# Final combine and layer norm reworked: residual rows prefetched during the expert phase, an eight-slot software pipeline, normalisation moved to ScalarE

A Trainium2 kernel in raw Bass, reviewed for correctness before it was run.

## The reference

~~~python
import numpy as np
import jax
import jax.numpy as jnp
def _softmax(x, axis=-1):
    return jax.nn.softmax(x, axis=axis)
def _gelu(x):
    return jax.nn.gelu(x, approximate=True)
def _silu(x):
    return jax.nn.silu(x)
def _sigmoid(x):
    return jax.nn.sigmoid(x)
def _layernorm(x, axis=-1, eps=1e-05):
    m = jnp.mean(x, axis=axis, keepdims=True)
    v = jnp.var(x, axis=axis, keepdims=True)
    return (x - m) / jnp.sqrt(v + eps)
def _scatter_add(tgt, idx, src, axis=0):
    return tgt.at[idx].add(src)
def _segment_sum(src, seg, n):
    return jax.ops.segment_sum(src, seg, n)
kernel_name = 'mk_seq_postln_d1_jaxref_r4_f63afd'
def setup_inputs(seed: int=0):
    np.random.seed(seed)
    _w = jnp.asarray
    def _L0_attn_setup():
        import jax, jax.numpy as jnp
        import numpy as np
        import math
        D = 512
        H = 16
        KV = 4
        DH = D // H
        REP = H // KV
        LAMBDA_INIT = 0.8 - 0.6 * math.exp(-0.3 * 0)
        ROPE_BASE = 10000.0
        EPS = 1e-05
        def _rope(x, cos, sin):
            x1, x2 = (x[..., ::2], x[..., 1::2])
            c = cos[None, None]
            s = sin[None, None]
            o1 = x1 * c - x2 * s
            o2 = x1 * s + x2 * c
            return jnp.stack([o1, o2], axis=-1).reshape(x.shape)
        def _forward(x, Wq, Wk, Wv, Wo, lambda_q1, lambda_k1, lambda_q2, lambda_k2, gn_w, gn_b):
            B, T, _ = x.shape
            q = (x @ Wq).reshape(B, T, H, 2 * DH).transpose(0, 2, 1, 3)
            k = (x @ Wk).reshape(B, T, KV, 2 * DH).transpose(0, 2, 1, 3)
            v = (x @ Wv).reshape(B, T, KV, 2 * DH).transpose(0, 2, 1, 3)
            q1, q2 = (q[..., :DH], q[..., DH:])
            k1, k2 = (k[..., :DH], k[..., DH:])
            inv = 1.0 / ROPE_BASE ** (jnp.arange(0, DH, 2, dtype=jnp.float32) / DH)
            freqs = jnp.arange(T, dtype=jnp.float32)[:, None] * inv[None, :]
            cos, sin = (jnp.cos(freqs), jnp.sin(freqs))
            q1, q2 = (_rope(q1, cos, sin), _rope(q2, cos, sin))
            k1, k2 = (_rope(k1, cos, sin), _rope(k2, cos, sin))
            k1 = jnp.repeat(k1, REP, axis=1)
            k2 = jnp.repeat(k2, REP, axis=1)
            v = jnp.repeat(v, REP, axis=1)
            mask = jnp.triu(jnp.full((T, T), -jnp.inf, dtype=x.dtype), k=1)[None, None]
            scale = 1.0 / math.sqrt(DH)
            s1 = jnp.einsum('bhtd,bhsd->bhts', q1, k1) * scale + mask
            s2 = jnp.einsum('bhtd,bhsd->bhts', q2, k2) * scale + mask
            a1 = jax.nn.softmax(s1, axis=-1)
            a2 = jax.nn.softmax(s2, axis=-1)
            lam = jnp.exp(jnp.sum(lambda_q1 * lambda_k1)) - jnp.exp(jnp.sum(lambda_q2 * lambda_k2)) + LAMBDA_INIT
            diff = a1 - lam * a2
            out = jnp.einsum('bhts,bhsd->bhtd', diff, v)
            out = out.transpose(0, 2, 1, 3)
            mean = jnp.mean(out, axis=(1, 3), keepdims=True)
            var = jnp.var(out, axis=(1, 3), keepdims=True)
            out = (out - mean) * jax.lax.rsqrt(var + EPS)
            out = out * gn_w.reshape(1, 1, H, 2 * DH) + gn_b.reshape(1, 1, H, 2 * DH)
            out = out.reshape(B, T, 2 * H * DH) * (1.0 - LAMBDA_INIT)
            return out @ Wo
        key = jax.random.key(seed)
        ks = jax.random.split(key, 12)
        B, T = (1, 512)
        s = 0.02
        return {'x': jax.random.normal(ks[0], (B, T, D), jnp.float32), 'Wq': jax.random.normal(ks[1], (D, 2 * H * DH), jnp.float32) * s, 'Wk': jax.random.normal(ks[2], (D, 2 * KV * DH), jnp.float32) * s, 'Wv': jax.random.normal(ks[3], (D, 2 * KV * DH), jnp.float32) * s, 'Wo': jax.random.normal(ks[4], (2 * H * DH, D), jnp.float32) * s, 'lambda_q1': jax.random.normal(ks[5], (DH,), jnp.float32) * 0.1, 'lambda_k1': jax.random.normal(ks[6], (DH,), jnp.float32) * 0.1, 'lambda_q2': jax.random.normal(ks[7], (DH,), jnp.float32) * 0.1, 'lambda_k2': jax.random.normal(ks[8], (DH,), jnp.float32) * 0.1, 'gn_w': jnp.ones((2 * H * DH,), jnp.float32), 'gn_b': jnp.zeros((2 * H * DH,), jnp.float32)}
    _L0_attn_in = _L0_attn_setup()
    def _L0_ffn_setup():
        import jax, jax.numpy as jnp
        import numpy as np
        B, S, H = (4, 512, 512)
        I = 352
        E = 8
        K = 2
        key = jax.random.key(seed)
        ks = jax.random.split(key, 5)
        sc_h = 1.0 / np.sqrt(H)
        sc_i = 1.0 / np.sqrt(I)
        return {'hidden_states': jax.random.normal(ks[0], (B, S, H), dtype=jnp.float32), 'gate_w': jax.random.normal(ks[1], (E, H), dtype=jnp.float32) * sc_h, 'w_gate': jax.random.normal(ks[2], (E, H, I), dtype=jnp.float32) * sc_h, 'w_up': jax.random.normal(ks[3], (E, H, I), dtype=jnp.float32) * sc_h, 'w_down': jax.random.normal(ks[4], (E, I, H), dtype=jnp.float32) * sc_i}
    _L0_ffn_in = _L0_ffn_setup()
    _d = {'L0_attn_x': _L0_attn_in['x'], 'L0_attn_Wq': _L0_attn_in['Wq'], 'L0_attn_Wk': _L0_attn_in['Wk'], 'L0_attn_Wv': _L0_attn_in['Wv'], 'L0_attn_Wo': _L0_attn_in['Wo'], 'L0_attn_lambda_q1': _L0_attn_in['lambda_q1'], 'L0_attn_lambda_k1': _L0_attn_in['lambda_k1'], 'L0_attn_lambda_q2': _L0_attn_in['lambda_q2'], 'L0_attn_lambda_k2': _L0_attn_in['lambda_k2'], 'L0_attn_gn_w': _L0_attn_in['gn_w'], 'L0_attn_gn_b': _L0_attn_in['gn_b'], 'L0_ffn_gate_w': _L0_ffn_in['gate_w'], 'L0_ffn_w_gate': _L0_ffn_in['w_gate'], 'L0_ffn_w_up': _L0_ffn_in['w_up'], 'L0_ffn_w_down': _L0_ffn_in['w_down']}
    _x0 = _d['L0_attn_x']
    _d['L0_attn_x'] = jax.random.normal(jax.random.fold_in(jax.random.key(seed), 1), (8, 512, 512), dtype=_x0.dtype)
    del _x0
    return _d
def reference(L0_attn_x, L0_attn_Wq, L0_attn_Wk, L0_attn_Wv, L0_attn_Wo, L0_attn_lambda_q1, L0_attn_lambda_k1, L0_attn_lambda_q2, L0_attn_lambda_k2, L0_attn_gn_w, L0_attn_gn_b, L0_ffn_gate_w, L0_ffn_w_gate, L0_ffn_w_up, L0_ffn_w_down):
    def _L0_attn_ref(x, Wq, Wk, Wv, Wo, lambda_q1, lambda_k1, lambda_q2, lambda_k2, gn_w, gn_b):
        import jax, jax.numpy as jnp
        import numpy as np
        import math
        D = 512
        H = 16
        KV = 4
        DH = D // H
        REP = H // KV
        LAMBDA_INIT = 0.8 - 0.6 * math.exp(-0.3 * 0)
        ROPE_BASE = 10000.0
        EPS = 1e-05
        def _rope(x, cos, sin):
            x1, x2 = (x[..., ::2], x[..., 1::2])
            c = cos[None, None]
            s = sin[None, None]
            o1 = x1 * c - x2 * s
            o2 = x1 * s + x2 * c
            return jnp.stack([o1, o2], axis=-1).reshape(x.shape)
        def _forward(x, Wq, Wk, Wv, Wo, lambda_q1, lambda_k1, lambda_q2, lambda_k2, gn_w, gn_b):
            B, T, _ = x.shape
            q = (x @ Wq).reshape(B, T, H, 2 * DH).transpose(0, 2, 1, 3)
            k = (x @ Wk).reshape(B, T, KV, 2 * DH).transpose(0, 2, 1, 3)
            v = (x @ Wv).reshape(B, T, KV, 2 * DH).transpose(0, 2, 1, 3)
            q1, q2 = (q[..., :DH], q[..., DH:])
            k1, k2 = (k[..., :DH], k[..., DH:])
            inv = 1.0 / ROPE_BASE ** (jnp.arange(0, DH, 2, dtype=jnp.float32) / DH)
            freqs = jnp.arange(T, dtype=jnp.float32)[:, None] * inv[None, :]
            cos, sin = (jnp.cos(freqs), jnp.sin(freqs))
            q1, q2 = (_rope(q1, cos, sin), _rope(q2, cos, sin))
            k1, k2 = (_rope(k1, cos, sin), _rope(k2, cos, sin))
            k1 = jnp.repeat(k1, REP, axis=1)
            k2 = jnp.repeat(k2, REP, axis=1)
            v = jnp.repeat(v, REP, axis=1)
            mask = jnp.triu(jnp.full((T, T), -jnp.inf, dtype=x.dtype), k=1)[None, None]
            scale = 1.0 / math.sqrt(DH)
            s1 = jnp.einsum('bhtd,bhsd->bhts', q1, k1) * scale + mask
            s2 = jnp.einsum('bhtd,bhsd->bhts', q2, k2) * scale + mask
            a1 = jax.nn.softmax(s1, axis=-1)
            a2 = jax.nn.softmax(s2, axis=-1)
            lam = jnp.exp(jnp.sum(lambda_q1 * lambda_k1)) - jnp.exp(jnp.sum(lambda_q2 * lambda_k2)) + LAMBDA_INIT
            diff = a1 - lam * a2
            out = jnp.einsum('bhts,bhsd->bhtd', diff, v)
            out = out.transpose(0, 2, 1, 3)
            mean = jnp.mean(out, axis=(1, 3), keepdims=True)
            var = jnp.var(out, axis=(1, 3), keepdims=True)
            out = (out - mean) * jax.lax.rsqrt(var + EPS)
            out = out * gn_w.reshape(1, 1, H, 2 * DH) + gn_b.reshape(1, 1, H, 2 * DH)
            out = out.reshape(B, T, 2 * H * DH) * (1.0 - LAMBDA_INIT)
            return out @ Wo
        return _forward(x, Wq, Wk, Wv, Wo, lambda_q1, lambda_k1, lambda_q2, lambda_k2, gn_w, gn_b)
    def _L0_ffn_ref(hidden_states, gate_w, w_gate, w_up, w_down):
        import jax, jax.numpy as jnp
        import numpy as np
        B, S, H = (4, 512, 512)
        I = 352
        E = 8
        K = 2
        b, s, h = hidden_states.shape
        x = hidden_states.reshape(-1, h)
        router_logits = x @ gate_w.T
        routing_weights = jax.nn.softmax(router_logits, axis=-1)
        topk_w, topk_i = jax.lax.top_k(routing_weights, K)
        topk_w = topk_w / jnp.sum(topk_w, axis=-1, keepdims=True)
        out = jnp.zeros_like(x)
        for e in range(w_gate.shape[0]):
            w_e = jnp.sum(jnp.where(topk_i == e, topk_w, 0.0), axis=-1)
            gated = jax.nn.silu(x @ w_gate[e]) * (x @ w_up[e])
            out = out + w_e[:, None] * (gated @ w_down[e])
        return out.reshape(b, s, h)
    x = L0_attn_x
    x = _layernorm(x + _L0_attn_ref(x, L0_attn_Wq, L0_attn_Wk, L0_attn_Wv, L0_attn_Wo, L0_attn_lambda_q1, L0_attn_lambda_k1, L0_attn_lambda_q2, L0_attn_lambda_k2, L0_attn_gn_w, L0_attn_gn_b), axis=-1)
    x = _layernorm(x + _L0_ffn_ref(x, L0_ffn_gate_w, L0_ffn_w_gate, L0_ffn_w_up, L0_ffn_w_down), axis=-1)
    return x
_drawn_inputs = setup_inputs
def setup_inputs(seed=0):
    import zlib
    import numpy as np
    out = dict(_drawn_inputs(seed))
    spreads = {'L0_attn_gn_w': (1.0, 0.2), 'L0_attn_gn_b': (0.0, 0.1)}
    factors = {'L0_attn_lambda_k1': 3.094, 'L0_attn_lambda_q2': 3.78, 'L0_attn_lambda_k2': 8.0}
    for name, (base, spread) in spreads.items():
        noise = np.random.default_rng([zlib.crc32(name.encode()), seed]).standard_normal(out[name].shape)
        drawn = base * np.exp(spread * noise) if base else spread * noise
        out[name] = jnp.asarray(drawn.astype(out[name].dtype))
    for name, factor in factors.items():
        out[name] = (out[name] * factor).astype(out[name].dtype)
    return out
~~~

## The kernel before

This version passed the check below.

Parts that the change does not touch are left out, as marked.

~~~python
from contextlib import ExitStack
import math
import numpy as np
import concourse.bass as bass
from concourse import mybir
F32 = mybir.dt.float32
F32R = mybir.dt.float32r
BF16 = mybir.dt.bfloat16
I32 = mybir.dt.int32
U32 = mybir.dt.uint32
ALU = mybir.AluOpType
ACT = mybir.ActivationFunctionType
AX = mybir.AxisListType.X
P = 128
B, T, D = 8, 512, 512
H, KV, DH = 16, 4, 32
HD = 2 * DH
RK = H // KV
NT = T // P
DC = D // P
FC = H * HD // P
CQ = RK * HD + 2 * HD
NG = 2 * RK + 2
E, TOPK, I = 8, 2, 352
N = B * T
R = N + P
MT = (TOPK * N + E * (P - 1)) // P + 1
MT += MT % 2
IC = [(o, min(P, I - o)) for o in range(0, I, P)]
EPS = 1e-5
LAMBDA_INIT = 0.8 - 0.6 * math.exp(-0.3 * 0)
NEG = -3.0e38
UNITS = [(0, (0, 1)), (0, (2, 3)), (1, (0, 1)), (1, (2, 3))] + [(i, (h,)) for i in (2, 3) for h in range(RK)]
NU = len(UNITS)
UB = NU * KV
assert UB % 6 == 0
LAG_T, LAG_V = 3, 4
PREP = {0: [("proj", 0)], 2: [("proj", 1)], 3: [("stack", 0)], 4: [("proj", 2)], 5: [("stack", 1)], 6: [("proj", 3)],
        7: [("stack", 2), ("stack", 3)], 8: [("stack", 4), ("stack", 5)], 9: [("stack", 6), ("stack", 7)],
        10: [("stack", 8)], 11: [("stack", 9)]}
PREP_ORDER = [x for s in sorted(PREP) for x in PREP[s]]
PREP_N = len(PREP_ORDER)
PREP_LEAD = 2 * NT + NG
TAIL_PE = {c + 3: [("ctxT", c)] for c in range(FC)}
TAIL_PE[13] = [("gn", 0)]
OP0 = 20
for _i in range(NT):
    for _q in range(4):
# ... lines 49 to 55 left out
TAIL_ORDER = [("ctxT", c) for c in range(FC)] + [("gn", 0)] + [("oproj", i) for i in range(NT)] \
    + [("xT", i) for i in range(NT)] + [("logits", 0), ("rank", 0)]
TAIL_N = len(TAIL_ORDER)
def layer_kernel(nc, x, xT_d, wqkv_d, wo_d, lam_d, gnw_d, gnb_d, gate_d, wg_d, wu_d, wd_d,
                 rope_cos_d, rope_sin_d, ident_d, identb_d, maskb_d, tri_d, avg_d, small_d, plan_d, out):
    x1_dram = nc.dram_tensor("x1_rows", [N, D], F32, kind="Internal").ap()
    xs_dram = nc.dram_tensor("expert_in_rows", [E * R, D], F32, kind="Internal").ap()
    ys_dram = nc.dram_tensor("expert_out_rows", [MT * P, D], F32, kind="Internal").ap()
    wsplit_dram = nc.dram_tensor("wqkv_split", [P, KV, DC, 2, CQ], F32, kind="Internal").ap()
    with ExitStack() as keep:
        def sbk(name, shape, dt=F32):
            return keep.enter_context(nc.sbuf_tensor(name, shape, dt))
        ident = sbk("ident", [P, P])
        ones = sbk("ones", [P, P])
        slots = sbk("slots", [P, N // P, TOPK], U32)
        wts = sbk("wts", [P, N // P, TOPK])
        msum = sbk("msum", [P, E])
        exp_tab = sbk("exp_tab", [1, MT], I32)
        row_tab = sbk("row_tab", [1, MT], I32)
        out_slots = sbk("out_slots", [P, N // P, TOPK], U32)
        attention_block(nc, x, xT_d, wqkv_d, wo_d, lam_d, gnw_d, gnb_d, gate_d, rope_cos_d, rope_sin_d,
                        ident_d, identb_d, maskb_d, tri_d, avg_d, small_d, x1_dram, xs_dram, wsplit_dram,
                        ident, ones, slots, wts, msum)
        with ExitStack() as weights:
            wgu = weights.enter_context(nc.sbuf_tensor("wgu", [P, E * DC * 2 * I], F32))
            wd = weights.enter_context(nc.sbuf_tensor("wd", [P, E * len(IC) * D], F32))
            ew_in = [weights.enter_context(nc.semaphore(f"expert_w_in{e}")) for e in range(E)]
            wgu_v = wgu[:].rearrange("p (e c g i) -> p e c g i", e=E, c=DC, g=2)
            wd_v = wd[:].rearrange("p (e c d) -> p e c d", e=E, c=len(IC))
            def load_weights(sp, e):
                for g, w in enumerate((wg_d, wu_d)):
                    sp.dma_start(wgu_v[:, e, :, g, :], w[e].rearrange("(c p) i -> p c i", p=P)).then_inc(ew_in[e], 16)
                sp.dma_start(wd_v[:, e, 0:2, :], wd_d[e, 0:2 * P].rearrange("(c p) d -> p c d", p=P)).then_inc(ew_in[e], 16)
                sp.dma_start(wd_v[0:I - 2 * P, e, 2, :], wd_d[e, 2 * P:I]).then_inc(ew_in[e], 16)
            plan_block(nc, plan_d, load_weights, xs_dram, ones, msum, slots, out_slots,
                       exp_tab, row_tab)
            expert_block(nc, wgu, wd, ew_in, load_weights, xs_dram, ys_dram, ident, exp_tab, row_tab)
        combine_block(nc, x1_dram, ys_dram, out_slots, wts, out)
def attention_block(nc, x, xT_d, wqkv_d, wo_d, lam_d, gnw_d, gnb_d, gate_d, rope_cos_d, rope_sin_d,
                    ident_d, identb_d, maskb_d, tri_d, avg_d, small_d, x1_dram, xs_dram, wsplit_dram,
                    ident, ones, slots, wts, msum):
    with ExitStack() as ctx:
        def sb(name, shape, dt=F32):
            return ctx.enter_context(nc.sbuf_tensor(name, shape, dt))
        def pb(name, shape, dt=F32):
            return ctx.enter_context(nc.psum_tensor(name, shape, dt))
        def sem(name):
            return ctx.enter_context(nc.semaphore(name))
        wqkv = [sb(f"wqkv{r}", [P, DC, 2, CQ], F32R) for r in range(2)]
        wo = sb("wo", [P, FC, D])
        gate = sb("gate", [P, DC, E])
        rcos = sb("rcos", [P, NT, 2, DH // 2])
        rsin = sb("rsin", [P, NT, 2, DH // 2])
        identb = sb("identb", [P, P], BF16)
        maskb = sb("maskb", [P, P], BF16)
        tri = sb("tri", [P, P])
# ... lines 112 to 168 left out
        S = [pb(f"S{r}", [P, 1024]) for r in range(2)]
        PTp = pb("PTp", [P, 512])
        O = pb("O", [P, RK, HD])
# ... lines 172 to 220 left out
        NCONST = 13
# ... lines 222 to 230 left out
        wparts = [w[:] for w in wqkv] + [
            w[:].rearrange("p a b -> p (a b)")[:, 0:DC * 2 * CQ].rearrange("p (c s f) -> p c s f", c=DC, s=2) for w in qT]
        def prep_count(b, kv, kind, j, last=False):
            n = PREP_ORDER.index((kind, j))
            less = sum(k == "proj" for k, _ in PREP_ORDER[:n]) if last and kv == KV - 2 else 0
# ... lines 236 to 238 left out
        ACT_TAIL = [("ctxT", c) for c in range(FC)] + [("xT", i) for i in range(NT)]
        DVE_TAIL = [("gn", 0)] + [("oproj", i) for i in range(NT)] + [("logits", 0), ("rank", 0)]
# ... lines 241 to 268 left out
        def _(sp):
# ... lines 270 to 281 left out
            def load_x(b):
                sp.dma_start(x1[:], x[b].rearrange("(i p) d -> p i d", p=P)).then_inc(x_in, 16)
            def store_x1(b):
                sp.wait_ge(x1_ready, NT * (b + 1))
# ... lines 286 to 305 left out
        def _(pool):
            ROPE_OPS = 12
            def times(out_, in_, table):
                for kind, g0, g1 in ((0, 0, 2 * RK), (1, 2 * RK, NG)):
                    tab = table[:, :, kind:kind + 1, :].broadcast_to([P, NT, g1 - g0, DH // 2])
                    nc.gpsimd.tensor_tensor(out_[:, :, g0:g1], in_[:, :, g0:g1], tab, ALU.mult).then_inc(rope_step, 1)
            def rope(n, kv, first_ever=False):
                pool.wait_ge(prep_out, proj_out(n))
                if not (isinstance(n, int) and n == 0):
# ... lines 315 to 324 left out
                times(rb, x1_, rsin)
                pool.wait_ge(rope_step, base + 4)
                nc.gpsimd.tensor_tensor(oe[:, :, :, :, 0], ra[:], rb[:], ALU.subtract).then_inc(rope_step, 1)
                pool.wait_ge(rope_step, base + 5)
                times(ra, x0, rsin)
                times(rb, x1_, rcos)
                pool.wait_ge(rope_step, base + 9)
                nc.gpsimd.tensor_tensor(oe[:, :, :, :, 1], ra[:], rb[:], ALU.add).then_inc(rope_done, 1)
                pool.wait_ge(hi_done, n + 1)
                r2 = roped[:].rearrange("p t g d -> p (t g) d")
                nc.gpsimd.tensor_tensor(split[:, :, 3 * DH:4 * DH], r2, split[:, :, 0:DH], ALU.subtract) \
                  .then_inc(rope_step, 1)
                pool.wait_ge(rope_step, base + 10)
                apart(pool)
                s4 = split[:].rearrange("p (t g) f -> p t g f", g=NG)
                nc.gpsimd.tensor_copy(s4[:, :, 0:2 * RK, 2 * DH:3 * DH], s4[:, :, 0:2 * RK, 3 * DH:4 * DH]) \
                  .then_inc(rope_step, 1)
                nc.gpsimd.tensor_copy(s4[:, :, 2 * RK:NG, DH:2 * DH], s4[:, :, 2 * RK:NG, 3 * DH:4 * DH]) \
                  .then_inc(rope_step, 1)
                pool.wait_ge(rope_step, base + 12)
                nc.gpsimd.nop().then_inc(split_done, 1)
            def proj_out(n):
                if isinstance(n, int) and n < 2:
# ... lines 348 to 369 left out
            def send(b):
                pool.wait_ge(slots_ready, b + 1)
                apart(pool)
                nc.gpsimd.tensor_copy(idx[:], slots[:, bass.ds(b * NT, NT), :]).then_inc(idx_copied, 1)
                pool.wait_ge(idx_copied, b + 1)
                pool.wait_ge(x1_ready, NT * (b + 1))
# ... lines 376 to 390 left out
        def _(pe):
# ... lines 392 to 455 left out
            def tail_task(b, task):
# ... lines 457 to 465 left out
                elif kind == "gn":
                    pe.wait_ge(st_ready, b + 1)
                    tail_bank_free(pe, b, *task)
                    nc.tensor.matmul(tail[:, 0:2 * FC], avg[:], st2[:].rearrange("p c s -> p (c s)"),
                                     start=True, stop=True).then_inc(tail_full, 1)
                elif kind == "oproj":
                    i, q = task[1], task[2]
# ... lines 473 to 553 left out
        @block.scalar
        def _(act):
            def take_proj(t, count, n):
                act.wait_ge(prep_full, count)
                if t == 0 and not (isinstance(n, int) and n == 0):
                    act.wait_ge(rope_done, n)
                nc.scalar.activation(qkv[:, t, :], prep[:, 0:CQ], ACT.Copy).then_inc(prep_out, 1)
            def take_stack(g, count, kvn):
                act.wait_ge(prep_full, count)
                dst = qT[kvn % 2][:, g, :] if g < 2 * RK else kT[kvn % 2][:, g - 2 * RK, :]
                nc.scalar.activation(dst, prep[:], ACT.Copy).then_inc(prep_out, 1)
            def exps(s, u):
                i, heads = UNITS[s % NU]
                kv = s // NU
                act.wait_ge(max_ready, u + 1)
                at_least(act, mix_ready, u - 2)
                slot, w = (256 if i < 2 else 512), P * (i + 1)
# ... lines 571 to 577 left out
            def take_probsT(sl, u):
                i, heads = UNITS[sl % NU]
                w = len(heads) * (i + 1) * P
                act.wait_ge(pT_full, u + 1)
                at_least(act, ctx_full, u - 1)
                nc.scalar.activation(probsT[sl % 2][:, 0:w], PTp[:, 0:w], ACT.Copy).then_inc(pT_out, 1)
            def tail_task(b, task):
                kind = task[0]
                if kind == "ctxT":
                    c = task[1]
                    act.wait_ge(tail_full, tail_count(b, *task))
                    nc.scalar.activation(ctxT[:, c, :], tail[:], ACT.Copy).then_inc(tail_act, 1)
                elif kind == "xT":
                    act.wait_ge(tail_full, tail_count(b, *task))
                    nc.scalar.activation(ctxT[:, task[1], :], tail[:], ACT.Copy).then_inc(tail_act, 1)
                elif kind == "gn":
                    act.wait_ge(gvar_ready, b + 1)
                    nc.scalar.activation(gsd[:], gvar[:], ACT.Sqrt, bias=eps_t[:, 0:1]).then_inc(gsd_ready, 1)
                elif kind == "ln":
                    act.wait_ge(mv_ready, b + 1)
                    nc.scalar.activation(xsd[:], mv[:, :, 1], ACT.Sqrt, bias=eps_t[:, 0:1]).then_inc(xsd_ready, 1)
                elif kind == "wt":
                    act.wait_ge(dl_ready, b + 1)
                    nc.scalar.activation(ed[:], dl[:], ACT.Exp).then_inc(ed_ready, 1)
            def round_x(b):
                act.wait_ge(xT_in, 16 * (b + 1))
                nc.scalar.activation(xh[:], x1[:], ACT.Copy).then_inc(xh_ready, 1)
            mine = {s: list(v) for s, v in TAIL_PE.items()}
# ... lines 606 to 637 left out
            round_x(0)
            act.wait_ge(lam_step, 3)
            nc.scalar.activation(lam_e[:], lam_s[:], ACT.Exp).then_inc(lam_exp, 1)
            for n in range(2):
                for t in range(NT):
                    take_proj(t, n * NT + t + 1, n)
            act.wait_ge(wsplit_stored, 16 * KV)
            for g in range(NG):
                take_stack(g, 2 * NT + g + 1, 0)
            batches(nc.scalar, body, end)
        @block.vector
        def _(dve):
# ... lines 650 to 663 left out
            def maxes(s, u):
# ... lines 665 to 667 left out
                v = S[s % 2][:, 0:k * slot].rearrange("p (k w) -> p k w", w=slot)[:, :, 0:w]
                nc.vector.tensor_reduce(neg_max[s % 3][:, 0:k], v, AX, ALU.max, negate=True).then_inc(max_ready, 1)
            def inverse_sums(sl, u):
                i, heads = UNITS[sl % NU]
# ... lines 672 to 674 left out
                L, Q = sums[kv % 2], rsum[kv % 2]
                nc.vector.reciprocal(Q[:, i, :, h0:h0 + nh], L[:, i, :, h0:h0 + nh]).then_inc(rsum_step, 1)
            def ratios(sl, u):
                i, heads = UNITS[sl % NU]
# ... lines 679 to 682 left out
                nc.vector.scalar_tensor_tensor(out=rr[:, i, h0:h0 + nh], in0=L[:, i, 0, h0:h0 + nh],
                                               scalar=neg_lam[:, 0:1], in1=Q[:, i, 1, h0:h0 + nh],
                                               op0=ALU.mult, op1=ALU.mult).then_inc(rho_step, 1)
            def mix(sl, u):
                i, heads = UNITS[sl % NU]
# ... lines 688 to 697 left out
            def scale_out(b, sl, u):
# ... lines 699 to 705 left out
                nc.vector.tensor_tensor(ctxn[:, i, kv * RK * HD:(kv + 1) * RK * HD].rearrange("p (h d) -> p h d", h=RK),
                                        O[:], rsum[kv % 2][:, i, 0, :].unsqueeze(2).broadcast_to([P, RK, HD]),
                                        ALU.mult).then_inc(ctx_scaled, 1)
            links = [0]
            LINKS = 21
# ... lines 711 to 714 left out
            def tail_work(b, what, j):
# ... lines 716 to 721 left out
                elif what == "gstats":
# ... lines 723 to 726 left out
                    link(b, nc.vector.tensor_tensor(st2[:, :, 1], st[:, :, 0], st[:, :, 0], ALU.mult))
                    nc.vector.tensor_tensor(st2[:, :, 1], st2[:, :, 1], st[:, :, 1], ALU.add).then_inc(st_ready, 1)
                elif what == "gvar":
                    dve.wait_ge(tail_full, tail_count(b, "gn", 0))
# ... lines 731 to 733 left out
                    link(b, nc.vector.tensor_tensor(gvar[:], gst[:, :, 0], gst[:, :, 0], ALU.mult))
                    nc.vector.tensor_tensor(gvar[:], gst[:, :, 1], gvar[:], ALU.subtract).then_inc(gvar_ready, 1)
                elif what == "gaffine":
                    dve.wait_ge(gsd_ready, b + 1)
# ... lines 738 to 748 left out
                elif what == "resid":
                    if j == 0:
                        dve.wait_ge(x_in, 16 * (b + 1))
                    dve.wait_ge(tail_full, tail_count(b, "oproj", j))
                    nc.vector.tensor_tensor(x1[:, j, :], tail[:], x1[:, j, :], ALU.add).then_inc(tail_dve, 1)
                    dve.wait_ge(tail_dve, b * len(DVE_TAIL) + DVE_TAIL.index(("oproj", j)) + 1)
                    link(b, nc.vector.bn_stats(out=bx[:, j, :], in_=x1[:, j, :]))
# ... lines 756 to 759 left out
                elif what == "ln":
# ... lines 761 to 763 left out
                    nc.vector.tensor_scalar(x1[:, j, :], x1[:, j, :], mv[:, j, 0:1], xrs[:, j:j + 1],
                                            ALU.subtract, ALU.mult).then_inc(x1_ready, 1)
                elif what == "route":
                    dve.wait_ge(tail_full, tail_count(b, "logits", 0))
# ... lines 768 to 776 left out
                    link(b, ins)
                    nc.vector.tensor_tensor(dl[:], top[:, :, 1], top[:, :, 0], ALU.subtract).then_inc(dl_ready, 1)
                    link(b, nc.vector.tensor_copy(topf[:], topi[:, :, 0:2]))
                    for k in range(TOPK):
                        ins = nc.vector.tensor_tensor(pick[:, k], small[:, 0], topf[:, :, k:k + 1].broadcast_to([P, NT, E]),
                                                      ALU.is_equal)
                    link(b, ins)
                    nc.vector.tensor_tensor(member[:], pick[:, 0], pick[:, 1], ALU.add).then_inc(member_ready, 1)
                elif what == "slots":
                    dve.wait_ge(tail_full, tail_count(b, "rank", 0))
                    nc.vector.tensor_tensor(rank[:].rearrange("p i e -> p (i e)"), tail[:, 0:NT * E],
                                            small[:, 1].rearrange("p i e -> p (i e)"), ALU.add).then_inc(tail_dve, 1)
                    dve.wait_ge(tail_dve, b * len(DVE_TAIL) + DVE_TAIL.index(("rank", 0)) + 1)
                    for k in range(TOPK):
# ... lines 791 to 794 left out
                    link(b, nc.vector.tensor_reduce(slotf[:].rearrange("p k i -> p (k i)"),
                                                    pr[:].rearrange("p k i e -> p (k i) e"), AX, ALU.add))
                    nc.vector.tensor_copy(slots[:, here, :], slotf[:].rearrange("p k i -> p i k")).then_inc(slots_ready, 1)
                    dve.wait_ge(ed_ready, b + 1)
                    link(b, nc.vector.tensor_scalar(ed1[:], ed[:], 1.0, None, ALU.add))
# ... lines 800 to 846 left out
            def low_x(b):
                dve.wait_ge(xh_ready, b + 1)
                nc.vector.tensor_tensor(xl[:], x1[:], xh[:].bitcast(F32), ALU.subtract).then_inc(xl_ready, 1)
            nc.vector.memset(ones[:], 1.0)
            nc.vector.memset(msum[:], 0.0)
# ... lines 852 to 854 left out
            for kv in range(KV):
                hi, lo = wparts[kv][:, :, 0, :], wparts[kv][:, :, 1, :]
                nc.vector.tensor_copy(hi, wraw[kv]).then_inc(wh_ready, 1)
                dve.wait_ge(wh_ready, kv + 1)
                nc.vector.tensor_tensor(lo, wraw[kv], hi.bitcast(F32), ALU.subtract).then_inc(wl_ready, 1)
            dve.wait_ge(consts_in, 16 * NCONST)
            lv = lam_in[:].rearrange("p (c two) d -> p c two d", two=2)
            nc.vector.tensor_tensor(lam_pr[:], lv[:, :, 0], lv[:, :, 1], ALU.mult).then_inc(lam_step, 1)
            dve.wait_ge(lam_step, 2)
            nc.vector.tensor_reduce(lam_s[:], lam_pr[:], AX, ALU.add).then_inc(lam_step, 1)
            dve.wait_ge(lam_exp, 1)
            nc.vector.scalar_tensor_tensor(out=neg_lam[:], in0=lam_e[:, 1:2], scalar=-LAMBDA_INIT, in1=lam_e[:, 0:1],
                                           op0=ALU.add, op1=ALU.subtract).then_inc(lam_ready, 1)
            dve.wait_ge(lam_ready, 1)
            high_parts(0)
# ... lines 870 to 872 left out
HI_STEP = 0
X_STEP = 8
HI_LAG = 1
def plan_block(nc, plan_d, load_weights, xs_dram, ones, msum, slots, out_slots, exp_tab, row_tab):
    with ExitStack() as ctx:
        def sb(name, shape, dt=F32):
            return ctx.enter_context(nc.sbuf_tensor(name, shape, dt))
        def sem(name):
            return ctx.enter_context(nc.semaphore(name))
# ... lines 882 to 902 left out
        cps = ctx.enter_context(nc.psum_tensor("cps", [P, E], F32))
# ... lines 904 to 917 left out
        def _(pe):
            nc.tensor.matmul(cps[:], ones[:], msum[:], start=True, stop=True).then_inc(cnt_full, 1)
        @block.gpsimd
        def _(pool):
# ... lines 922 to 927 left out
        def _(dve):
            links = [0]
            def link(ins):
                links[0] += 1
                ins.then_inc(chain, 1)
                dve.wait_ge(chain, links[0])
            nc.vector.memset(zrow[:], 0.0)
            dve.wait_ge(plan_in, 16)
# ... lines 936 to 947 left out
            link(ins)
            link(nc.vector.tensor_reduce(so[:], hop[:].rearrange("p e s -> p s e"), AX, ALU.add))
            link(nc.vector.tensor_tensor(so[:], so[:], sf[:], ALU.add))
            nc.vector.tensor_copy(out_slots[:].rearrange("p t k -> p (t k)"), so[:])
            link(nc.vector.tensor_tensor(cp[:], incl, nt[0:1, :].unsqueeze(1).broadcast_to([1, E, E]), ALU.mult))
            link(nc.vector.tensor_reduce(ci[:], cp[:], AX, ALU.add))
            link(nc.vector.tensor_tensor(ge[:], kio, ci[:].unsqueeze(1).broadcast_to([1, MT, E]), ALU.is_ge))
            link(nc.vector.tensor_tensor(gn[:], ge[:], nt[0:1, :].unsqueeze(1).broadcast_to([1, MT, E]), ALU.mult))
            nc.vector.tensor_reduce(ek[:], ge[:], AX, ALU.add)
            link(nc.vector.tensor_reduce(sk[:], gn[:], AX, ALU.add))
            link(nc.vector.tensor_scalar(live[:], ge[:, :, E - 1], -1.0, 1.0, ALU.mult, ALU.add))
            link(nc.vector.tensor_tensor(jk[:], kio[:, :, 0], sk[:], ALU.subtract))
            link(nc.vector.tensor_tensor(jk[:], jk[:], live[:], ALU.mult))
            link(nc.vector.tensor_tensor(ek[:], ek[:], live[:], ALU.mult))
            link(nc.vector.tensor_scalar(rk[:], ek[:], float(R), None, ALU.mult))
            link(nc.vector.scalar_tensor_tensor(out=rk[:], in0=jk[:], scalar=float(P), in1=rk[:],
                                                op0=ALU.mult, op1=ALU.add))
            nc.vector.tensor_copy(exp_tab[:], ek[:])
            link(nc.vector.tensor_copy(row_tab[:], rk[:]))
def expert_block(nc, wgu, wd, ew_in, load_weights, xs_dram, ys_dram, ident, exp_tab, row_tab):
    with ExitStack() as ctx:
        def sb(name, shape, dt=F32):
            return ctx.enter_context(nc.sbuf_tensor(name, shape, dt))
        def pb(name, shape):
            return ctx.enter_context(nc.psum_tensor(name, shape, F32))
        def sem(name):
            return ctx.enter_context(nc.semaphore(name))
        GU = 2 * I
        xin = [sb(f"xin{r}", [P, D]) for r in range(2)]
        xinT = [sb(f"xinT{r}", [P, D]) for r in range(2)]
        sg = [sb(f"sg{r}", [P, I]) for r in range(2)]
        hid = [sb(f"hid{r}", [P, I]) for r in range(2)]
        hidT = [sb(f"hidT{r}", [P, 3 * P]) for r in range(2)]
        yo = [sb(f"yo{r}", [P, D]) for r in range(2)]
        xTp = pb("xTp", [P, 512])
        G = [pb(f"G{r}", [P, 512]) for r in range(2)]
        U = [pb(f"U{r}", [P, 512]) for r in range(2)]
        hTp = pb("hTp", [P, 512])
        Y = [pb(f"Y{r}", [P, 512]) for r in range(2)]
# ... lines 987 to 996 left out
        y_full = sem("y_full")
        y_out = sem("y_out")
        y_stored = [sem(f"y_stored{r}") for r in range(2)]
        block = ctx.enter_context(nc.Block())
        @block.sync
        def _(sp):
            def load(k, r, wait):
                row = nc.sync.value_load(row_tab[0:1, bass.ds(k, 1)], min_val=0, max_val=(E - 1) * R + N)
                if wait:
                    sp.wait_ge(xT_full, k - 1)
                sp.dma_start(xin[r][:], xs_dram[bass.ds(row, P), :]).then_inc(rows_in[r], 16)
            load(0, 0, False)
            load(1, 1, False)
            load_weights(sp, 1)
            for m in range(1, E - 1):
                for r in range(2):
                    load(m * 2 + r, r, True)
                load_weights(sp, m + 1)
            with nc.sync.Fori(E - 1, MT // 2) as m:
                for r in range(2):
                    load(m * 2 + r, r, True)
        @block.scalar
        def _(act):
            def take_xT(k, r):
                act.wait_ge(xT_full, k + 1)
                if not (isinstance(k, int) and k < 2):
                    act.wait_ge(gu_full, k - 1)
                nc.scalar.activation(xinT[r][:], xTp[:], ACT.Copy).then_inc(xT_out, 1)
            def silu(k, r):
                act.wait_ge(g_full, k + 1)
                if not (isinstance(k, int) and k < 2):
                    act.wait_ge(hid_ready, k - 1)
                nc.scalar.activation(sg[r][:], G[r][:, 0:I], ACT.Silu).then_inc(silu_done, 1)
            def store(k, r):
                act.wait_ge(y_out, k + 1)
                act.dma_start(ys_dram[bass.ds(k * P, P), :], yo[r][:]).then_inc(y_stored[r], 16)
            take_xT(0, 0)
            take_xT(1, 1)
# ... lines 1035 to 1047 left out
            for r in range(2):
                act.wait_ge(y_stored[r], 16 * MT // 2)
        @block.gpsimd
        def _(pool):
            for e in range(E):
                pool.wait_ge(ew_in[e], 16 * 4)
                pool.sem_inc(w_ready, 1)
        @block.tensor
        def _(pe):
# ... lines 1057 to 1086 left out
            def down(k, r, e):
# ... lines 1088 to 1094 left out
                mm.then_inc(y_full, 1)
            def step(k, r, last=False):
                if not last:
                    e1 = expert(k + 1)
# ... lines 1099 to 1119 left out
        def _(dve):
            def hidden(k, r):
                dve.wait_ge(silu_done, k + 1)
                dve.wait_ge(gu_full, k + 1)
                if not (isinstance(k, int) and k < 2):
                    dve.wait_ge(hT_full, k - 1)
                nc.vector.tensor_tensor(hid[r][:], U[r][:, 0:I], sg[r][:], ALU.mult).then_inc(hid_ready, 1)
            def take_hT(k, r):
                dve.wait_ge(hT_full, k + 1)
# ... lines 1129 to 1133 left out
            def take_y(k, r):
                dve.wait_ge(y_full, k + 1)
                if not (isinstance(k, int) and k < 2):
                    dve.wait_ge(y_stored[r], 16 * (k // 2) if isinstance(k, int) else (k - r) * 8)
                nc.vector.tensor_copy(yo[r][:], Y[r][:]).then_inc(y_out, 1)
            hidden(0, 0)
            take_hT(0, 0)
            def pair(m):
                for r in range(2):
                    k = m * 2 + r
                    hidden(k + 1, 1 - r)
                    take_y(k, r)
                    take_hT(k + 1, 1 - r)
            pair(0)
            with nc.vector.Fori(1, MT // 2 - 1) as m:
                pair(m)
            hidden(MT - 1, 1)
            take_y(MT - 2, 0)
            take_hT(MT - 1, 1)
            take_y(MT - 1, 1)
def combine_block(nc, x1_dram, ys_dram, slots, wts, out):
    NTT = N // P
    with ExitStack() as ctx:
        def sb(name, shape, dt=F32):
            return ctx.enter_context(nc.sbuf_tensor(name, shape, dt))
        def sem(name):
            return ctx.enter_context(nc.semaphore(name))
        G = 4
        ya = [sb(f"ya{r}", [P, TOPK, D]) for r in range(G)]
        xr = [sb(f"xr{r}", [P, D]) for r in range(G)]
        res = [sb(f"res{r}", [P, D]) for r in range(G)]
        idx = [sb(f"cidx{r}", [P, TOPK], U32) for r in range(G)]
        bs = [sb(f"bs{r}", [P, 6]) for r in range(G)]
        mv = [sb(f"cmv{r}", [P, 2]) for r in range(G)]
        sd = [sb(f"sd{r}", [P, 1]) for r in range(G)]
        rs = [sb(f"rs{r}", [P, 1]) for r in range(G)]
        eps_t = sb("ceps", [P, 1])
        gathered = [sem(f"gathered{r}") for r in range(G)]
        x_in = [sem(f"cx_in{r}") for r in range(G)]
        idx_ready = sem("cidx_ready")
        summed = sem("summed")
        mv_ready = sem("cmv_ready")
        sd_ready = sem("sd_ready")
        chain = sem("cchain")
        eps_set = sem("eps_set")
        done = sem("cdone")
        stored = [sem(f"stored{r}") for r in range(G)]
        waited = sem("cwaited")
        def apart(e):
            e.sem_inc(waited, 1)
        block = ctx.enter_context(nc.Block())
        rounds = NTT // G
        out_f = out.rearrange("b t d -> (b t) d")
        @block.sync
        def _(sp):
            with nc.sync.Fori(0, rounds) as m:
                for r in range(G):
                    t = m * G + r
                    sp.wait_ge(idx_ready, t + 1)
                    sp.dma_start(xr[r][:], x1_dram[bass.ds(t * P, P), :]).then_inc(x_in[r], 16)
        @block.gpsimd
        def _(pool):
            def gather(t, r, wait):
                if wait:
                    pool.wait_ge(summed, t - G + 1)
                    apart(pool)
                nc.gpsimd.tensor_copy(idx[r][:], slots[:, bass.ds(t, 1), :].rearrange("p a k -> p (a k)")) \
                  .then_inc(idx_ready, 1)
                pool.wait_ge(idx_ready, t + 1)
                apart(pool)
                for k in range(TOPK):
                    nc.gpsimd.indirect_dma_start(ya[r][:, k, :], None, ys_dram,
                                                 bass.IndirectOffsetOnAxis(ap=idx[r][:, k:k + 1], axis=0)) \
                      .then_inc(gathered[r], 16)
            for r in range(G):
                gather(r, r, False)
            with nc.gpsimd.Fori(1, rounds) as m:
                for r in range(G):
                    gather(m * G + r, r, True)
        @block.scalar
        def _(act):
            def root(t, r):
                act.wait_ge(mv_ready, t + 1)
                nc.scalar.activation(sd[r][:], mv[r][:, 1:2], ACT.Sqrt, bias=eps_t[:, 0:1]).then_inc(sd_ready, 1)
            def store(t, r):
                act.wait_ge(done, t + 1)
                act.dma_start(out_f[bass.ds(t * P, P), :], res[r][:]).then_inc(stored[r], 16)
            act.wait_ge(eps_set, 1)
            with nc.scalar.Fori(0, rounds) as m:
                for r in range(G):
                    root(m * G + r, r)
                    store(m * G + r, r)
            for r in range(G):
                act.wait_ge(stored[r], 16 * rounds)
        @block.vector
        def _(dve):
            CH = 4
            nc.vector.memset(eps_t[:], EPS).then_inc(eps_set, 1)
            def tile(m, r, wait):
                t = m * G + r
                base = t * CH
                w = wts[:, bass.ds(t, 1), :].rearrange("p a k -> p (a k)")
                dve.wait_ge(gathered[r], 32 * (m + 1))
                dve.wait_ge(x_in[r], 16 * (m + 1))
                if wait:
                    dve.wait_ge(stored[r], 16 * m)
                nc.vector.scalar_tensor_tensor(out=res[r][:], in0=ya[r][:, 0, :], scalar=w[:, 0:1], in1=xr[r][:],
                                               op0=ALU.mult, op1=ALU.add).then_inc(chain, 1)
                dve.wait_ge(chain, base + 1)
                nc.vector.scalar_tensor_tensor(out=res[r][:], in0=ya[r][:, 1, :], scalar=w[:, 1:2], in1=res[r][:],
                                               op0=ALU.mult, op1=ALU.add).then_inc(summed, 1)
                dve.wait_ge(summed, t + 1)
                nc.vector.bn_stats(out=bs[r][:], in_=res[r][:]).then_inc(chain, 1)
                dve.wait_ge(chain, base + 2)
                apart(dve)
                nc.vector.bn_aggr(mv[r][:], bs[r][:]).then_inc(mv_ready, 1)
                dve.wait_ge(sd_ready, t + 1)
                nc.vector.reciprocal(rs[r][:], sd[r][:]).then_inc(chain, 1)
                dve.wait_ge(chain, base + 3)
                nc.vector.tensor_scalar(res[r][:], res[r][:], mv[r][:, 0:1], rs[r][:, 0:1],
                                        ALU.subtract, ALU.mult).then_inc(done, 1)
                dve.wait_ge(done, t + 1)
                nc.vector.nop().then_inc(chain, 1)
            for r in range(G):
                tile(0, r, False)
            with nc.vector.Fori(1, rounds) as m:
                for r in range(G):
                    tile(m, r, True)
def kernel(L0_attn_x, L0_attn_Wq, L0_attn_Wk, L0_attn_Wv, L0_attn_Wo, L0_attn_lambda_q1, L0_attn_lambda_k1,
           L0_attn_lambda_q2, L0_attn_lambda_k2, L0_attn_gn_w, L0_attn_gn_b, L0_ffn_gate_w, L0_ffn_w_gate,
           L0_ffn_w_up, L0_ffn_w_down):
    import concourse.bacc as _bacc
    from concourse.bass_utils import run_bass_kernel_spmd as _run
    import ml_dtypes
    def c(a):
        return np.ascontiguousarray(np.asarray(a))
    x = c(L0_attn_x)
    Wq, Wk, Wv = (c(a).reshape(DC, P, KV, -1) for a in (L0_attn_Wq, L0_attn_Wk, L0_attn_Wv))
    arrays = {
        "x": x,
        "xT": c(x.reshape(B, T, DC, P).transpose(3, 0, 2, 1)),
        "wqkv": c(np.concatenate([Wq, Wk, Wv], axis=3).transpose(1, 0, 2, 3)),
        "wo": c(c(L0_attn_Wo).reshape(FC, P, D).transpose(1, 0, 2)),
        "lam": c(np.stack([c(L0_attn_lambda_q1), c(L0_attn_lambda_k1), c(L0_attn_lambda_q2), c(L0_attn_lambda_k2)])),
        "gnw": c(c(L0_attn_gn_w).reshape(FC, P).T),
        "gnb": c(c(L0_attn_gn_b).reshape(FC, P).T),
# ... lines 1280 to 1306 left out
    args = [nc.dram_tensor(f"in_{n}", arrays[n].shape, mybir.dt.from_np(arrays[n].dtype), kind="ExternalInput").ap()
            for n in names]
    o = nc.dram_tensor("out_y", (B, T, D), F32, kind="ExternalOutput").ap()
# ... lines 1310 to 1313 left out
~~~

## The change

The change shortens the tail of the kernel. The first eight residual tiles are loaded into `x_early` while the experts still run, and the other 24 get a place of their own in `x_late`, so they can be fetched a round ahead. The per-tile chain on VectorE is staggered over three neighbouring tiles, so that each wait is covered by other work. The last normalising pass becomes a ScalarE `Identity` activation with `scale = 1/sd` and `bias = -mean/sd`.

~~~diff
--- before.py
+++ after.py
@@ -26,8 +26,9 @@
 R = N + P
 MT = (TOPK * N + E * (P - 1)) // P + 1
 MT += MT % 2
 IC = [(o, min(P, I - o)) for o in range(0, I, P)]
+EARLY = 8
 EPS = 1e-5
 LAMBDA_INIT = 0.8 - 0.6 * math.exp(-0.3 * 0)
 NEG = -3.0e38
 UNITS = [(0, (0, 1)), (0, (2, 3)), (1, (0, 1)), (1, (2, 3))] + [(i, (h,)) for i in (2, 3) for h in range(RK)]
@@ -75,8 +76,10 @@
         out_slots = sbk("out_slots", [P, N // P, TOPK], U32)
         attention_block(nc, x, xT_d, wqkv_d, wo_d, lam_d, gnw_d, gnb_d, gate_d, rope_cos_d, rope_sin_d,
                         ident_d, identb_d, maskb_d, tri_d, avg_d, small_d, x1_dram, xs_dram, wsplit_dram,
                         ident, ones, slots, wts, msum)
+        x_early = sbk("x_early", [P, EARLY, D])
+        x_early_in = keep.enter_context(nc.semaphore("x_early_in"))
         with ExitStack() as weights:
             wgu = weights.enter_context(nc.sbuf_tensor("wgu", [P, E * DC * 2 * I], F32))
             wd = weights.enter_context(nc.sbuf_tensor("wd", [P, E * len(IC) * D], F32))
             ew_in = [weights.enter_context(nc.semaphore(f"expert_w_in{e}")) for e in range(E)]
@@ -88,10 +91,10 @@
                 sp.dma_start(wd_v[:, e, 0:2, :], wd_d[e, 0:2 * P].rearrange("(c p) d -> p c d", p=P)).then_inc(ew_in[e], 16)
                 sp.dma_start(wd_v[0:I - 2 * P, e, 2, :], wd_d[e, 2 * P:I]).then_inc(ew_in[e], 16)
             plan_block(nc, plan_d, load_weights, xs_dram, ones, msum, slots, out_slots,
                        exp_tab, row_tab)
-            expert_block(nc, wgu, wd, ew_in, load_weights, xs_dram, ys_dram, ident, exp_tab, row_tab)
-        combine_block(nc, x1_dram, ys_dram, out_slots, wts, out)
+            expert_block(nc, wgu, wd, ew_in, load_weights, xs_dram, ys_dram, x1_dram, x_early, x_early_in, ident, exp_tab, row_tab)
+        combine_block(nc, x1_dram, ys_dram, out_slots, wts, x_early, x_early_in, out)
 def attention_block(nc, x, xT_d, wqkv_d, wo_d, lam_d, gnw_d, gnb_d, gate_d, rope_cos_d, rope_sin_d,
                     ident_d, identb_d, maskb_d, tri_d, avg_d, small_d, x1_dram, xs_dram, wsplit_dram,
                     ident, ones, slots, wts, msum):
     with ExitStack() as ctx:
@@ -963,9 +966,9 @@
             link(nc.vector.scalar_tensor_tensor(out=rk[:], in0=jk[:], scalar=float(P), in1=rk[:],
                                                 op0=ALU.mult, op1=ALU.add))
             nc.vector.tensor_copy(exp_tab[:], ek[:])
             link(nc.vector.tensor_copy(row_tab[:], rk[:]))
-def expert_block(nc, wgu, wd, ew_in, load_weights, xs_dram, ys_dram, ident, exp_tab, row_tab):
+def expert_block(nc, wgu, wd, ew_in, load_weights, xs_dram, ys_dram, x1_dram, x_early, x_early_in, ident, exp_tab, row_tab):
     with ExitStack() as ctx:
         def sb(name, shape, dt=F32):
             return ctx.enter_context(nc.sbuf_tensor(name, shape, dt))
         def pb(name, shape):
@@ -1011,9 +1014,15 @@
             for m in range(1, E - 1):
                 for r in range(2):
                     load(m * 2 + r, r, True)
                 load_weights(sp, m + 1)
-            with nc.sync.Fori(E - 1, MT // 2) as m:
+            with nc.sync.Fori(E - 1, E - 1 + EARLY) as m:
+                for r in range(2):
+                    load(m * 2 + r, r, True)
+                t = m - (E - 1)
+                sp.dma_start(x_early[:, bass.ds(t, 1), :].rearrange("p a d -> p (a d)"),
+                             x1_dram[bass.ds(t * P, P), :]).then_inc(x_early_in, 16)
+            with nc.sync.Fori(E - 1 + EARLY, MT // 2) as m:
                 for r in range(2):
                     load(m * 2 + r, r, True)
         @block.scalar
         def _(act):
@@ -1150,32 +1159,36 @@
             hidden(MT - 1, 1)
             take_y(MT - 2, 0)
             take_hT(MT - 1, 1)
             take_y(MT - 1, 1)
-def combine_block(nc, x1_dram, ys_dram, slots, wts, out):
+def combine_block(nc, x1_dram, ys_dram, slots, wts, x_early, x_early_in, out):
     NTT = N // P
     with ExitStack() as ctx:
         def sb(name, shape, dt=F32):
             return ctx.enter_context(nc.sbuf_tensor(name, shape, dt))
         def sem(name):
             return ctx.enter_context(nc.semaphore(name))
-        G = 4
+        G = EARLY
         ya = [sb(f"ya{r}", [P, TOPK, D]) for r in range(G)]
-        xr = [sb(f"xr{r}", [P, D]) for r in range(G)]
+        x_late = sb("x_late", [P, NTT - G, D])
         res = [sb(f"res{r}", [P, D]) for r in range(G)]
         idx = [sb(f"cidx{r}", [P, TOPK], U32) for r in range(G)]
         bs = [sb(f"bs{r}", [P, 6]) for r in range(G)]
         mv = [sb(f"cmv{r}", [P, 2]) for r in range(G)]
         sd = [sb(f"sd{r}", [P, 1]) for r in range(G)]
         rs = [sb(f"rs{r}", [P, 1]) for r in range(G)]
+        nb = [sb(f"nb{r}", [P, 1]) for r in range(G)]
         eps_t = sb("ceps", [P, 1])
         gathered = [sem(f"gathered{r}") for r in range(G)]
         x_in = [sem(f"cx_in{r}") for r in range(G)]
         idx_ready = sem("cidx_ready")
+        first_added = sem("first_added")
         summed = sem("summed")
+        bn_done = sem("bn_done")
         mv_ready = sem("cmv_ready")
         sd_ready = sem("sd_ready")
-        chain = sem("cchain")
+        rs_ready = sem("rs_ready")
+        nb_ready = sem("nb_ready")
         eps_set = sem("eps_set")
         done = sem("cdone")
         stored = [sem(f"stored{r}") for r in range(G)]
         waited = sem("cwaited")
@@ -1185,13 +1198,14 @@
         rounds = NTT // G
         out_f = out.rearrange("b t d -> (b t) d")
         @block.sync
         def _(sp):
-            with nc.sync.Fori(0, rounds) as m:
+            with nc.sync.Fori(1, rounds) as m:
                 for r in range(G):
                     t = m * G + r
-                    sp.wait_ge(idx_ready, t + 1)
-                    sp.dma_start(xr[r][:], x1_dram[bass.ds(t * P, P), :]).then_inc(x_in[r], 16)
+                    sp.wait_ge(idx_ready, t - G + 1)
+                    sp.dma_start(x_late[:, bass.ds(t - G, 1), :].rearrange("p a d -> p (a d)"),
+                                 x1_dram[bass.ds(t * P, P), :]).then_inc(x_in[r], 16)
         @block.gpsimd
         def _(pool):
             def gather(t, r, wait):
                 if wait:
@@ -1214,52 +1228,83 @@
         def _(act):
             def root(t, r):
                 act.wait_ge(mv_ready, t + 1)
                 nc.scalar.activation(sd[r][:], mv[r][:, 1:2], ACT.Sqrt, bias=eps_t[:, 0:1]).then_inc(sd_ready, 1)
-            def store(t, r):
+            def normalise(t, r):
+                act.wait_ge(nb_ready, t + 1)
+                nc.scalar.activation(res[r][:], res[r][:], ACT.Identity, bias=nb[r][:, 0:1],
+                                     scale=rs[r][:, 0:1]).then_inc(done, 1)
                 act.wait_ge(done, t + 1)
                 act.dma_start(out_f[bass.ds(t * P, P), :], res[r][:]).then_inc(stored[r], 16)
             act.wait_ge(eps_set, 1)
-            with nc.scalar.Fori(0, rounds) as m:
+            for r in range(G):
+                root(r, r)
+                if r >= 1:
+                    normalise(r - 1, r - 1)
+            with nc.scalar.Fori(1, rounds) as m:
                 for r in range(G):
-                    root(m * G + r, r)
-                    store(m * G + r, r)
+                    t = m * G + r
+                    root(t, r)
+                    normalise(t - 1, (r - 1) % G)
+            normalise(NTT - 1, G - 1)
             for r in range(G):
                 act.wait_ge(stored[r], 16 * rounds)
         @block.vector
         def _(dve):
-            CH = 4
             nc.vector.memset(eps_t[:], EPS).then_inc(eps_set, 1)
-            def tile(m, r, wait):
+            def weights(t):
+                return wts[:, bass.ds(t, 1), :].rearrange("p a k -> p (a k)")
+            def add_first(m, r):
                 t = m * G + r
-                base = t * CH
-                w = wts[:, bass.ds(t, 1), :].rearrange("p a k -> p (a k)")
                 dve.wait_ge(gathered[r], 32 * (m + 1))
-                dve.wait_ge(x_in[r], 16 * (m + 1))
-                if wait:
+                if isinstance(m, int):
+                    xr = x_early[:, r, :]
+                else:
+                    xr = x_late[:, bass.ds(t - G, 1), :].rearrange("p a d -> p (a d)")
+                    dve.wait_ge(x_in[r], 16 * m)
                     dve.wait_ge(stored[r], 16 * m)
-                nc.vector.scalar_tensor_tensor(out=res[r][:], in0=ya[r][:, 0, :], scalar=w[:, 0:1], in1=xr[r][:],
-                                               op0=ALU.mult, op1=ALU.add).then_inc(chain, 1)
-                dve.wait_ge(chain, base + 1)
-                nc.vector.scalar_tensor_tensor(out=res[r][:], in0=ya[r][:, 1, :], scalar=w[:, 1:2], in1=res[r][:],
-                                               op0=ALU.mult, op1=ALU.add).then_inc(summed, 1)
+                nc.vector.scalar_tensor_tensor(out=res[r][:], in0=ya[r][:, 0, :], scalar=weights(t)[:, 0:1], in1=xr,
+                                               op0=ALU.mult, op1=ALU.add).then_inc(first_added, 1)
+            def add_second(t, r):
+                dve.wait_ge(first_added, t + 1)
+                nc.vector.scalar_tensor_tensor(out=res[r][:], in0=ya[r][:, 1, :], scalar=weights(t)[:, 1:2],
+                                               in1=res[r][:], op0=ALU.mult, op1=ALU.add).then_inc(summed, 1)
+            def stats(t, r):
                 dve.wait_ge(summed, t + 1)
-                nc.vector.bn_stats(out=bs[r][:], in_=res[r][:]).then_inc(chain, 1)
-                dve.wait_ge(chain, base + 2)
+                nc.vector.bn_stats(out=bs[r][:], in_=res[r][:]).then_inc(bn_done, 1)
+            def moments(t, r):
+                dve.wait_ge(bn_done, t + 1)
                 apart(dve)
                 nc.vector.bn_aggr(mv[r][:], bs[r][:]).then_inc(mv_ready, 1)
+            def inverse(t, r):
                 dve.wait_ge(sd_ready, t + 1)
-                nc.vector.reciprocal(rs[r][:], sd[r][:]).then_inc(chain, 1)
-                dve.wait_ge(chain, base + 3)
-                nc.vector.tensor_scalar(res[r][:], res[r][:], mv[r][:, 0:1], rs[r][:, 0:1],
-                                        ALU.subtract, ALU.mult).then_inc(done, 1)
-                dve.wait_ge(done, t + 1)
-                nc.vector.nop().then_inc(chain, 1)
+                nc.vector.reciprocal(rs[r][:], sd[r][:]).then_inc(rs_ready, 1)
+            def offset(t, r):
+                dve.wait_ge(rs_ready, t + 1)
+                nc.vector.scalar_tensor_tensor(out=nb[r][:], in0=mv[r][:, 0:1], scalar=-1.0, in1=rs[r][:],
+                                               op0=ALU.mult, op1=ALU.mult).then_inc(nb_ready, 1)
+            def step(m, r):
+                t = m * G + r
+                one, two = not isinstance(m, int) or r >= 1, not isinstance(m, int) or r >= 2
+                add_first(m, r)
+                if one:
+                    moments(t - 1, (r - 1) % G)
+                add_second(t, r)
+                if two:
+                    inverse(t - 2, (r - 2) % G)
+                stats(t, r)
+                if two:
+                    offset(t - 2, (r - 2) % G)
+            dve.wait_ge(x_early_in, 16 * EARLY)
             for r in range(G):
-                tile(0, r, False)
+                step(0, r)
             with nc.vector.Fori(1, rounds) as m:
                 for r in range(G):
-                    tile(m, r, True)
+                    step(m, r)
+            moments(NTT - 1, G - 1)
+            for t in (NTT - 2, NTT - 1):
+                inverse(t, t % G)
+                offset(t, t % G)
 def kernel(L0_attn_x, L0_attn_Wq, L0_attn_Wk, L0_attn_Wv, L0_attn_Wo, L0_attn_lambda_q1, L0_attn_lambda_k1,
            L0_attn_lambda_q2, L0_attn_lambda_k2, L0_attn_gn_w, L0_attn_gn_b, L0_ffn_gate_w, L0_ffn_w_gate,
            L0_ffn_w_up, L0_ffn_w_down):
     import concourse.bacc as _bacc
~~~

## The check

The check is the build for the chip, then a run in the instruction-level simulator with its race detector on. The run must end, and the outputs must be finite and agree with the reference within bounds. The ways it can end:

A. it passes
B. a data race: two accesses to the same memory (SBUF, PSUM or DRAM) that nothing orders, a PSUM bank conflict among them
C. a semaphore race: a wait that different increments can meet, or an increment or clear that is not ordered with a wait and can change what the wait sees
D. deadlock or hang: instructions wait on each other for ever, whether the build finds the cycle, the simulator stops, or the run times out
E. NaN or inf turns up in an output or on the way
F. wrong values: finite, but they differ from the reference by more than the check allows
G. a read of memory that was never written or still holds another tile's data, or an access out of bounds
H. the build refuses the kernel: no space, an operand or instruction that the hardware rules do not allow, or a check of the builder such as low-precision accumulation
I. the chip stops the program with an error

## The review, before the run

**Sizes.** MT = 72, so the new SP loops run 7..14 and 15..35, and together they cover the old range. NTT = 32, G = 8, rounds = 4. `x_early` takes 16 KiB per partition beside 136 KiB of weights and about 21 KiB of expert buffers, which fits. In combine, `ya` is 32 KiB, `x_late` 48, `res` 16 and `x_early` 16, which fits. `bass.ds(t - G, 1)` runs 0..23 of 24, and `m - (E - 1)` runs 0..7 of 8.

**`x_early`.** Eight SP DMAs add 16 each, and VectorE waits for the full total, `dve.wait_ge(x_early_in, 16 * EARLY)`. No partial wait exists. The tensor and its semaphore live in `keep`, below the weights, so nothing reuses the bytes. `x1_dram` was written in the attention block, which ends before this one. Safe.

**`res[r]`.** `add_first` waits `stored[r] >= 16*m`, which is exactly the m earlier stores. `add_second` waits `first_added`, and `stats` waits `summed`. ScalarE's in-place write waits `nb_ready`, which follows `bn_done`, `mv_ready`, `sd_ready` and `rs_ready` of the same tile. The store waits `done`. Only one store per `stored[r]` is ever in flight. Safe.

**`mv`, `bs`, `sd`, `rs`, `nb`.** Each is rewritten eight tiles later. By then the `stored[r]` wait, or ScalarE's order after `act.wait_ge(done, t + 1)`, covers every old reader. Safe.

**`ya`, `idx`, `gathered[r]`.** `gather(t)` waits `summed >= t-G+1`. By then VectorE has passed `gathered[r]` for the previous use and finished both adds. Safe.

**Counts and deadlock.** `moments`, `inverse` and `offset` each run 32 times, counting the epilogue for tiles 30 and 31. ScalarE runs `root` 32 times and `normalise` 7 + 24 + 1 = 32 times. `normalise(t-8)` needs `offset(t-8)`, issued in step t-6, so the `stored` wait in step t cannot close a cycle. SP needs only `gather(t-G)`.

**Numerics.** `x*rs + (-mean*rs)` is ordinary fp32 and equivalent. `Identity` takes pointer scale and bias. All operands start at partition 0.

**`x_in[r]`: the least trusted place.** The old code issued the load of tile t after `sp.wait_ge(idx_ready, t + 1)`. That implied `gather(t)`, hence `summed >= t-G+1`, hence that VectorE had already waited for the previous load on the same `x_in[r]`. One load per semaphore was in flight.

The new wait is `sp.wait_ge(idx_ready, t - G + 1)`, one round weaker. Take r = 0:
- Load 8 needs `idx_ready >= 1`, so it goes out at once.
- Load 16 needs `idx_ready >= 9`, which is `gather(8)`, which needs only `summed >= 1`, the second add of tile 0. That step reads `x_early` and never waits on `x_in[0]`.
- VectorE first waits `x_in[0] >= 16` in step 8.

So loads 8 and 16 can both be outstanding on `x_in[0]`, each worth 16, when the wait for 16 is pending. A mixture of the two can meet it while column 0 of `x_late` has not landed. Loads 16 and 24 relate the same way to the wait for 32, since load 24 needs only tile 8 summed. All eight r are alike.

Separate bytes in `x_late` remove the buffer hazard but not the shared count. Both loads come from SP, but the Trainium skill's DMA page says completion is not FIFO per issuing engine and asks for one semaphore per in-flight slot. The rest of the kernel follows that with `rows_in[r]`, `y_stored[r]` and full-total waits. Load 8 probably lands first in simulated time, but a detector working from ordering should still object. The change passes only if the detector treats one queue's completions as ordered.

A 0.24, B 0.08, C 0.60, D 0.01, E 0.01, F 0.01, G 0.02, H 0.02, I 0.01

Forecast: C

## The result

The version failed with a semaphore race.

~~~text
SemaphoreRace: DVE (I-11165) waits for semaphore $187 cx_in0 >= 16, which can be met by SP (I-10497) (incremented it to 16) and also by SP (I-10497) (incremented it to 32): on hardware the wait may pass after either.
~~~

## The repair

A later version passed the same check. Against the failing version:

~~~diff
--- before.py
+++ after.py
@@ -1196,19 +1196,19 @@
             e.sem_inc(waited, 1)
         block = ctx.enter_context(nc.Block())
         rounds = NTT // G
         out_f = out.rearrange("b t d -> (b t) d")
         @block.sync
         def _(sp):
             with nc.sync.Fori(1, rounds) as m:
                 for r in range(G):
                     t = m * G + r
-                    sp.wait_ge(idx_ready, t - G + 1)
+                    sp.wait_ge(idx_ready, t + 1)
                     sp.dma_start(x_late[:, bass.ds(t - G, 1), :].rearrange("p a d -> p (a d)"),
                                  x1_dram[bass.ds(t * P, P), :]).then_inc(x_in[r], 16)
         @block.gpsimd
         def _(pool):
             def gather(t, r, wait):
                 if wait:
                     pool.wait_ge(summed, t - G + 1)
                     apart(pool)
                 nc.gpsimd.tensor_copy(idx[r][:], slots[:, bass.ds(t, 1), :].rearrange("p a k -> p (a k)")) \
~~~

## Why

**The fault.** Each semaphore `x_in[r]` counts three loads, for tiles 8+r, 16+r and 24+r. Each load adds 16 through `x1_dram[bass.ds(t * P, P), :]).then_inc(x_in[r], 16)`. VectorE waits for the running totals 16, 32 and 48 with `dve.wait_ge(x_in[r], 16 * m)`. Such a total identifies a load only if the next load on the same semaphore cannot start before the previous total has been reached, which a consumer's passed wait for that total shows.

The changed line drops that condition: `sp.wait_ge(idx_ready, t - G + 1)`.

**Order of events for r = 0, with G = 8.**
- On trip m = 1, load 8 needs `idx_ready >= 1`, which the copy in `gather(0)` gives.
- On trip m = 2, load 16 needs `idx_ready >= 9`, which the copy in `gather(8)` gives.
- `gather(8)` waits for `summed >= 1`, which is the second add of tile 0. That tile reads `x_early`, so VectorE has not yet waited on `x_in[0]`.
- VectorE's first wait on `x_in[0]` is for 16, in `add_first` of tile 8. Tiles 1 to 7 come before it in VectorE's program.

Nothing therefore orders load 16 after that wait. Loads 8 and 16 can both be in flight, and either one's 16 can satisfy it.

This is what the tool prints: `cx_in0 >= 16` can be met by `SP (I-10497) (incremented it to 16)` and by the same instruction `(incremented it to 32)`. One instruction is named twice because one DMA in the loop body runs on successive trips. The totals 16 and 32 are those of trips m = 1 and m = 2.

By the same arithmetic, load 24 needs only tile 8 summed and can be in flight beside load 16 when the wait for 32 is pending. The other seven values of r follow the same pattern. The tool message names only `cx_in0`.

**The repair.** The whole repair is one line, `sp.wait_ge(idx_ready, t + 1)`. Load t now follows the index copy of `gather(t)`, which waits `summed >= t-G+1`, the second add of tile t-8.

For load 16 that means `summed >= 9`, so tile 8 has been added. VectorE must already have passed the wait for 16 on `x_in[0]`. For load 24 it means `summed >= 17`, which lies behind the wait for 32. Load 8 has no earlier user of its semaphore.

This is a cure and does not merely silence the check, because at most one load per semaphore is in flight. It also restores the wait of the version before the change. The price is lead: load t can no longer be issued a round before `gather(t)`. With that order, the 24 separate slots of `x_late` are no longer needed to protect a buffer. Eight slots indexed by r should do (not run).

A repair that keeps the longer lead could give each of the 24 late tiles its own semaphore, with the SP and VectorE loops over `m` unrolled, since a DMA in a loop body names one semaphore, and within the chip's semaphore limit (not run).

**Unrelated lines.** The staggered VectorE steps, the ScalarE `normalise`, the new semaphores of the chain and the `x_early` prefetch are the same in the passing version. The `x_early` loads share one semaphore but are waited for only in full, with `16 * EARLY`. The separate slots in `x_late` keep the data of different loads apart and do nothing for the shared count.

**Not settled.** No run shows whether a wrong value was ever read. No run shows what the longer lead would have gained in time.

## On a chip

It could do harm: the Trainium skill's page "DMA: Bandwidth & Descriptors" says the DMA engines finish independently, and that when two DMAs in flight share a semaphore, a later one's early completions can fill the count, with stale partitions seen on trn2. Here VectorE could read part of tile 8's slot in `x_late` before it landed. How often is not shown: load 8 may go out after one index copy and load 16 after nine, and no chip run is given.

## The review in hindsight

The review was right about both the cause and the letter. The deciding step was to ask what the old wait had implied beyond its literal value: "That implied `gather(t)`, hence `summed >= t-G+1`, hence that VectorE had already waited for the previous load on the same `x_in[r]`."

It then counted the new wait with real numbers. `idx_ready >= 9` leads to `gather(8)` and only to `summed >= 1`, on a tile that reads `x_early` and never touches `x_in[0]`. That gave the two loads and the wait for 16 that the tool later named.

It also kept the buffer apart from the count: "Separate bytes in `x_late` remove the buffer hazard but not the shared count." The chance of 0.24 left for a pass rested on one open question, whether the detector would treat completions of one queue as ordered. The run answered that it does not. No real flaw shows in the review.

## What to carry to other kernels

When a wait is relaxed to let DMAs run further ahead, list every ordering the old wait implied, including which consumer had already passed its own wait on the same semaphore. Giving each transfer its own bytes does not separate the transfers' counts. For each running-total wait on a DMA semaphore, check whether the next DMA on that semaphore can be issued before the wait has passed; if it can, look at one semaphore per in-flight slot, as the Trainium skill's DMA page asks, or at a single wait for the full total.
